# A change to a kernel

A Trainium2 kernel in raw Bass. Each change is traced through the code before it is run; then its result is given, and at the end why.

## The inputs

From the reference program:

~~~python
kernel_name = 'mk_flamingo_gated_d4_seqx_r8_5355d6'
~~~

The reference program's inputs, by name, type and shape:

~~~text
x: float32 [2, 256, 512]
ctx_4096: float32 [2, 512, 512]
g_xattn: float32 [4]
g_ffn: float32 [4]
L0_xattn_Wq: float32 [512, 4096]
L0_xattn_Wk: float32 [512, 512]
L0_xattn_Wv: float32 [512, 512]
L0_xattn_Wo: float32 [4096, 512]
L0_ffn_W_org: float32 [512, 512]
L0_ffn_lora_down: float32 [8, 512, 64]
L0_ffn_lora_up: float32 [8, 64, 512]
L0_ffn_lora_keys: float32 [8, 128]
L0_ffn_Wq: float32 [128, 512]
L1_xattn_Wq: float32 [1536, 512]
L1_xattn_Wk: float32 [384, 512]
L1_xattn_Wv: float32 [384, 512]
L1_xattn_Wo: float32 [512, 1536]
L1_ffn_route_w: float32 [8, 512]
L1_ffn_A: float32 [8, 16, 512]
L1_ffn_Bw: float32 [8, 512, 16]
L2_xattn_Wq: float32 [512, 512]
L2_xattn_Wk: float32 [512, 128]
L2_xattn_Wv: float32 [512, 128]
L2_xattn_Wo: float32 [512, 512]
L2_ffn_gate_w: float32 [1376, 512]
L2_ffn_up_w: float32 [1376, 512]
L2_ffn_down_w: float32 [512, 1376]
L2_ffn_gate_a: float32 [16, 512]
L2_ffn_gate_b: float32 [1376, 16]
L2_ffn_up_a: float32 [16, 512]
L2_ffn_up_b: float32 [1376, 16]
L2_ffn_down_a: float32 [16, 1376]
L2_ffn_down_b: float32 [512, 16]
L3_xattn_x1_scale: float32 [1]
L3_xattn_x1_zp: float32 [1]
L3_xattn_x2_scale: float32 [1]
L3_xattn_x2_zp: float32 [1]
L3_ffn_w_gate: float32 [1376, 512]
L3_ffn_w_up: float32 [1376, 512]
L3_ffn_w_down: float32 [512, 1376]
~~~

## The kernel

This version passes the check below. Parts that the changes do not touch are left out, as marked.

~~~python
from contextlib import ExitStack
import concourse.bass as bass
from concourse import mybir
ALU = mybir.AluOpType
ACT = mybir.ActivationFunctionType
AX = mybir.AxisListType
F32 = mybir.dt.float32
# ... lines 8 to 13 stand in the diff
B = 2
ROWS = 512
RT = ROWS // P
CTX = 512
S = CTX + ROWS // B
VT = S // P
HI, LO = 0, 1
PAIRS = ((HI, HI), (HI, LO), (LO, HI))
FH = 1376
FT = -(-FH // P)
FPAD = FT * P
QCH = 3 * FT
MXB = 32
NQ = D // MXB
RNE = 1.5 * 2.0 ** 23
# ... lines 29 to 31 left out
class Count:
    def __init__(self, sem):
        self.sem, self.n, self.it, self.per = sem, 0, None, 0
    def enter(self, it, per):
        self.it, self.per, self.base, self.n = it, per, self.n, 0
    def leave(self, trips):
        assert self.n == self.per, (self.sem, self.n, self.per)
        self.n, self.it = self.base + trips * self.per, None
    def at(self, n):
        return n if self.it is None else self.it * self.per + (self.base + n)
    def inc(self, instruction):
        instruction.then_inc(self.sem, 1)
        self.n += 1
        return self.n
    def wait(self, engine, n=None):
        engine.wait_ge(self.sem, self.at(self.n if n is None else n))
# ... lines 48 to 54 left out
        inner, last = {}, {}
# ... lines 56 to 64 left out
        self.place = {j: i + 1 for i, j in enumerate(order)}
# ... lines 66 to 82 left out
A0 = Attention("l0", 32, 4, 128)
A1 = Attention("l1", 16, 4, 96)
TAIL_BANKS = (7, 3, 4, 5)
AHEAD = 3
def build(nc, t, out):
    with ExitStack() as ctx:
        sems = {}
        def sem(name):
            if name not in sems:
                sems[name] = ctx.enter_context(nc.semaphore(name))
            return sems[name]
        def sb(name, shape, dt=F32, scope=ctx):
            return scope.enter_context(nc.sbuf_tensor(name, shape, dt))
        ps = ctx.enter_context(nc.psum_tensor("ps", [P, 8, 512], F32))
        w3gu = nc.dram_tensor("w3gu", (2, FPAD, D), BF16, kind="Internal").ap()
        w3d = nc.dram_tensor("w3d", (D, FPAD), BF16, kind="Internal").ap()
        def bank(b, n=512, p=P):
            return ps[0:p, b, 0:n]
        ident = sb("ident", [P, P])
        x = sb("x", [P, RT, D])
        xn = sb("xn", [P, RT, D])
# ... lines 104 to 106 left out
        stat = sb("stat", [P, RT, 6])
        mv = sb("mv", [P, RT, 2])
        vare = sb("vare", [P, RT])
        rstd = sb("rstd", [P, RT])
        neghalf = sb("neghalf", [P, RT])
        one = sb("one", [P, 1])
        dve_seq = Count(sem("dve_seq"))
# ... lines 114 to 142 left out
        with ExitStack() as grp:
            sb("kept", [P, 10, 512], F32, grp)
            worg = sb("worg", [P, KT, D], F32, grp)
            down = sb("down", [P, KT, D], F32, grp)
# ... lines 147 to 157 left out
        with ExitStack() as grp:
            wa = sb("wa", [P, KT, 136], F32, grp)
            wb = sb("wb", [P, D], F32, grp)
            top = sb("top", [P, RT, 1], F32, grp)
# ... lines 162 to 189 left out
        f2gb = sb("f2gb", [32, FT, 2, P])
        f2a_raw = sb("f2a_raw", [P, KT, 32])
        wguT = sb("wguT", [P, 2, KT, FPAD], BF16)
        wdT = sb("wdT", [P, FT, D], BF16)
        identb = sb("identb", [P, P], BF16)
        amax = sb("amax", [P, 64])
        minv = sb("minv", [P, 64])
        mscale = sb("mscale", [P, 3, 64], BF16)
# ... lines 198 to 203 stand in the diff
        rowc = sb("rowc", [P, RT])
        with ExitStack() as grp:
# ... lines 206 to 213 left out
            fh = sb("fh", [P, D], F32, grp)
            f2h = sb("f2h", [P, 2, 2, D], F32R, grp)
# ... lines 216 to 229 stand in the diff
        def layer_done(v, counter, value):
            v.wait_ge(counter, value)
            v.sem_inc(sem("layer_done"), 1)
# ... lines 233 to 243 stand in the diff
            for r in range(RT):
# ... lines 245 to 259 stand in the diff
            for r in range(RT):
                if u == 0 and r == 0:
                    pe.wait_ge(sem("const"), 4)
                pe.wait_ge(sem("rows_ready"), RT * u + r + 1)
                for k in range(KT):
                    last = nc.tensor.transpose(ps[:, first + r, k * P:(k + 1) * P], xn[:, r, k * P:(k + 1) * P], ident[:])
                last.then_inc(sem("turned"), 1)
        def turn_act(a, u, plain=False):
            for r in range(RT):
                a.wait_ge(sem("turned"), RT * u + r + 1)
                to = (xTf if plain else xT[:, HI])[:, :, r * P:(r + 1) * P]
                nc.scalar.activation(to, bank(TURN_BANK.get(u, 0) + r).rearrange("p (k c) -> p k c", k=KT),
                                     ACT.Copy).then_inc(sem("xT_hi"), 1)
        def turn_dve(v, u):
            for r in range(RT):
                v.wait_ge(sem("xT_hi"), RT * u + r + 1)
                nc.vector.tensor_tensor(xT[:, LO, :, r * P:(r + 1) * P],
                                        bank(TURN_BANK.get(u, 0) + r).rearrange("p (k c) -> p k c", k=KT),
                                        xT[:, HI, :, r * P:(r + 1) * P].bitcast(F32),
                                        ALU.subtract).then_inc(sem("xT_lo"), 1)
        EXP = 0x7F800000
        def blocks(ap):
            return ap.rearrange("p (b c) -> p b c", c=MXB)
        def per_block(ap):
            return ap.unsqueeze(2).to_broadcast([ap.shape[0], ap.shape[1], MXB])
# ... lines 285 to 291 left out
        def at(it, A, name, n):
            before = A0.kv * att_per(A0)["raw" if name.startswith("raw") else name] if A is A1 else 0
            return it * att_per(A)[name] + (before + n + (name in credit))
# ... lines 295 to 298 left out
        def att_total(A):
            return at(A.kv - 1, A, "w", A.jobs)
        def over_heads(engine, A, stream, between=None):
# ... lines 302 to 308 left out
        def att_sp(sp, A):
# ... lines 310 to 314 left out
            def store_weights(it, u):
                sp.wait_ge(sem("w3_done"), A.tile(it, u) * 4 + 8)
                sp.sem_inc(sem("w3_turn"), 1)
                gate_up = w3gu.rearrange("w (f p) n -> p f w n", p=P)
                down = w3d.rearrange("(k p) (f c) -> p f k c", p=P, c=P)
# ... lines 320 to 349 left out
        def att_pool(g, A, layer_norm):
# ... lines 351 to 367 left out
            def split(it, entries):
                for j in entries:
                    w, h = A.stream[j]
                    if w in "kv":
                        dst, src = wkv[:, j, :, 0:KT * A.hd], raw[:, j % 2, 0:KT * A.hd]
                        g.wait_ge(s["kv_full"], at(it, A, "kv_full", 0))
                    elif w == "q":
                        dst, src = wq[:, h % 2, :, 0:KT * A.hd], raw[:, j % 2, 0:KT * A.hd]
                        g.wait_ge(s["w_full"], at(it, A, "w_full", A.place["Q", h - 2, 0] if h >= 2 else 0))
                    else:
                        dst, src = wo[0:A.hd, h % 2], raw[0:A.hd, j % 2, :]
# ... lines 379 to 437 left out
                def wait(name, n):
                    pe.wait_ge(s[name], at(it, A, name, n))
# ... lines 440 to 506 left out
        def kv_dst(A, part, c):
# ... lines 508 to 512 left out
            src = bank(4 + c - 3, 4 * hd).rearrange("p (j d) -> p j d", j=4)
# ... lines 514 to 518 left out
        def att_act(a, A, gate):
            s = {n: sem(f"att_{n}") for n in att_per(A)}
            hd = A.hd
            def keys_or_values(it, c, full):
                a.wait_ge(s["kv_full"], at(it, A, "kv_full", full))
                to, src = kv_dst(A, HI, c)
# ... lines 525 to 538 left out
                def wait(name, n):
                    a.wait_ge(s[name], at(it, A, name, n))
# ... lines 541 to 575 left out
        def att_dve(v, A):
            s = {n: sem(f"att_{n}") for n in att_per(A)}
            hd = A.hd
            def keys_or_values(it, c, his):
                v.wait_ge(s["kv_hi"], at(it, A, "kv_hi", his))
                to, src = kv_dst(A, LO, c)
# ... lines 582 to 625 left out
            def head(it, ahead):
                def wait(name, n):
                    v.wait_ge(s[name], at(it, A, name, n))
                for n, inner, job in A.steps:
# ... lines 630 to 639 left out
                    if 2 <= n < A.items + 2:
# ... lines 641 to 643 left out
                        nc.vector.tensor_tensor(to, ps[:, 4:6, 0:S // 2].rearrange("p a (j c) -> p a j c", j=3),
                                                hi, ALU.subtract).then_inc(s["pT"], 1)
                    if n >= 5 and n % 2 == 1:
# ... lines 647 to 649 left out
                        nc.vector.tensor_tensor(oT[0:hd, h % 2, LO, b * 256:(b + 1) * 256], bank(6, 256, hd),
                                                oT[0:hd, h % 2, HI, b * 256:(b + 1) * 256].bitcast(F32),
                                                ALU.subtract).then_inc(s["oT"], 1)
# ... lines 653 to 659 left out
                    if job:
                        work(it, job)
                    if ahead and A.items <= n < A.items + 3:
# ... lines 663 to 668 stand in the diff
                keys_or_values(0, c, c + 1)
# ... lines 670 to 673 left out
        def mlp0_sp(sp):
            sp.wait_ge(sem("layer_done"), 1)
            for dst, name in ((down, "f0_down"), (worg, "f0_worg"), (up, "f0_up"), (fwq, "f0_wq")):
                sp.dma_start(dst[:], t[name].rearrange("(k p) n -> p k n", p=P)).then_inc(sem(name), 16)
# ... lines 678 to 736 left out
        def mlp0_dve(v):
            v.wait_ge(sem("xT_hi"), RT * 2)
            nc.vector.tensor_reduce(msum[:], xTf[:].rearrange("p k (b n) -> p k b n", b=B), AX.X,
                                    ALU.add).then_inc(sem("f0_msum"), 1)
# ... lines 741 to 746 left out
            nc.vector.tensor_scalar(coef[:], soft[:, 0:8], soft[:, 10:11], None, ALU.mult).then_inc(sem("f0_coef"), 1)
# ... lines 748 to 753 left out
            for k in range(KT):
                v.wait_ge(sem("f0_h"), k + 1)
                for b in range(B):
                    nc.vector.tensor_scalar(hT[:, k, b * 256:(b + 1) * 256], ps[:, k, b * 256:(b + 1) * 256],
                                            spread[:, k, b:b + 1], None, ALU.mult).then_inc(sem("f0_hT"), 1)
# ... lines 759 to 765 stand in the diff
            sp.dma_start(wb[:], t["f1_b"]).then_inc(sem("f1_b"), 16)
# ... lines 767 to 783 left out
        def mlp1_act(a):
            a.wait_ge(sem("f1_turned"), 1)
            nc.scalar.activation(whT[:], bank(0), ACT.Copy).then_inc(sem("f1_whT"), 1)
        def mlp1_dve(v):
# ... lines 788 to 803 left out
            dve_seq.inc(nc.vector.tensor_tensor(hit[:], hit[:], top[:].to_broadcast([P, RT, 8]), ALU.mult))
            dve_seq.wait(v)
            for r in range(RT):
                nc.vector.tensor_tensor(wh[:, r, :].rearrange("p (e n) -> p e n", e=8),
                                        ps[:, 4 + r, 0:P].rearrange("p (e n) -> p e n", e=8),
                                        hit[:, r, :].unsqueeze(2).to_broadcast([P, 8, 16]),
                                        ALU.mult).then_inc(sem("f1_wh"), 1)
# ... lines 811 to 817 stand in the diff
                sp.dma_start(dst[:], t[name].rearrange("(k p) n -> p k n", p=P)).then_inc(sem(name), 16)
        def att2_pool(g):
            g.wait_ge(sem("layer_done"), 4)
# ... lines 821 to 864 left out
        def att2_pe(pe):
# ... lines 866 to 930 left out
            def rows(g, before, n):
# ... lines 932 to 1010 left out
                    a.wait_ge(sem("layer_done"), 4)
# ... lines 1012 to 1074 left out
        def att2_dve(v):
# ... lines 1076 to 1089 left out
            def rows(g):
# ... lines 1091 to 1094 left out
                nc.vector.tensor_tensor(
# ... lines 1096 to 1098 left out
                    ALU.mult).then_inc(sem("l2_rows"), 1)
# ... lines 1100 to 1102 left out
            for n in range(STEPS2):
# ... lines 1104 to 1107 left out
                if i == 2 and g:
                    rows(g - 1)
            rows(G2 - 1)
            v.wait_ge(sem("l2_rows"), G2)
            v.sem_inc(sem("rows_ready"), RT)
        def att2_out_dve(v):
# ... lines 1114 to 1122 stand in the diff
            step(nc.vector.tensor_reduce(amax[:, 0:nb], blocks(src), AX.X, ALU.max, apply_absolute_value=True))
            step(nc.vector.tensor_scalar(amax[:, 0:nb], amax[:, 0:nb], 2.0 ** -100, None, ALU.max))
            dve_seq.inc(nc.vector.tensor_scalar(minv[:, 0:nb].bitcast(U32), amax[:, 0:nb].bitcast(U32), EXP, EXP,
# ... lines 1126 to 1146 stand in the diff
            for j in range(3):
                sp.dma_start(f2raw[:, j], t["f2_w"][j]).then_inc(sem(f"f2_raw{j}"), 16)
            sp.dma_start(f2gb[:], t["f2_gb"].rearrange("j r (w n) -> r j w n", w=2)).then_inc(sem("f2_gb"), 16)
            sp.dma_start(f2a_raw[:], t["f2_a"].rearrange("(k p) n -> p k n", p=P)).then_inc(sem("f2_a"), 16)
        def mlp2_sp(sp):
            sp.wait_ge(sem("layer_done"), 5)
            sp.dma_start(f2db[:], t["f2_db"]).then_inc(sem("f2_db"), 16)
            sp.dma_start(sz[:], t["l3_sz"].partition_broadcast(P)).then_inc(sem("l3_sz"), 16)
            sp.dma_start(ctxn[:], t["ctx"].rearrange("(c p) n -> p c n", p=P)).then_inc(sem("l3_ctx"), 16)
            sp.wait_ge(sem("w3_stored"), 32 * FT + 32)
            for j in range(3, FT):
# ... lines 1158 to 1160 left out
                if j in (4, 5):
                    sp.dma_start_transpose(wguT[:, j - 4], w3gu[j - 4]).then_inc(sem("m3_wT"), 16)
                if j == 6:
                    sp.dma_start_transpose(wdT[:], w3d).then_inc(sem("m3_wT"), 16)
        def f2_loads(j):
            return j // 3 * 16 + 16
        def f2_split_lo(g, part, n):
            lo, hi = W_COLS[part]
            g.wait_ge(sem(f"f2_{part}_hi"), n + 1)
            nc.gpsimd.tensor_tensor(f2w[:, n % 2, LO, lo:hi], f2raw[:, n % 3, lo:hi],
                                    f2w[:, n % 2, HI, lo:hi].bitcast(F32), ALU.subtract).then_inc(
# ... lines 1172 to 1176 left out
        def mlp2_pool(g):
            g.wait_ge(sem("layer_done"), 5)
            nc.gpsimd.memset(identb[:], 0.0).then_inc(sem("constb"), 1)
            nc.gpsimd.memset(onesb[:], 1.0).then_inc(sem("constb"), 1)
            g.wait_ge(sem("constb"), 2)
            nc.gpsimd.affine_select(out=identb[:], in_=identb[:], compare_op=ALU.not_equal, fill=1.0, base=0,
                                    pattern=[[-1, P]], channel_multiplier=1).then_inc(sem("constb"), 1)
# ... lines 1184 to 1189 stand in the diff
            for r in range(RT):
                nc.tensor.matmul(bank(r), zeros[:, 0:P], zeros[:], start=True, stop=False)
# ... lines 1192 to 1198 left out
            def gate_up(j):
                pe.wait_ge(sem("f2_wg"), j + 1)
                for w in range(2):
                    if j:
                        pe.wait_ge(sem(("f2_g", "f2_h")[w]), j)
                    for k in range(KT):
                        for wp, xp in PAIRS:
                            nc.tensor.matmul(bank(4 + w), f2w[:, j % 2, wp, w * D + k * P:w * D + (k + 1) * P],
                                             xT[:, xp, k, :], start=(k == 0 and (wp, xp) == PAIRS[0]), stop=False)
                    if j == 0 and w == 0:
                        pe.wait_ge(sem("f2_aT"), 1)
                        pe.wait_ge(sem("f2_gb"), 16)
                    nc.tensor.matmul(bank(4 + w), f2gb[:, j, w, :], f2aT[:],
                                     start=False, stop=True).then_inc(sem(("f2_gate", "f2_up")[w]), 1)
            def down_tile(j):
# ... lines 1214 to 1219 left out
                for wp, hp in PAIRS:
                    last = nc.tensor.matmul(bank(6, 512, 16), f2w[:, j % 2, wp, 3 * D:3 * D + 16],
                                            f2h[:, j % 2, hp, :], start=False,
                                            stop=(j == FT - 1 and (wp, hp) == PAIRS[-1]))
                last.then_inc(sem("f2_down"), 1)
            gate_up(0)
# ... lines 1226 to 1232 stand in the diff
                nc.tensor.matmul(bank(r), f2daT[:, r * P:(r + 1) * P], f2db[:], start=False,
                                 stop=True).then_inc(sem("f2_out"), 1)
        def f2_split_hi(a, part, n):
# ... lines 1236 to 1242 left out
            nc.scalar.activation(f2w[:, n % 2, HI, lo:hi], f2raw[:, n % 3, lo:hi],
                                 ACT.Copy).then_inc(sem(f"f2_{part}_hi"), 1)
# ... lines 1245 to 1249 left out
        def mlp2_act(a):
            a.wait_ge(sem("f2_a"), 16)
            a.wait_ge(sem("layer_done"), 5)
            nc.scalar.activation(f2a[:, HI], f2a_raw[:], ACT.Copy).then_inc(sem("f2_a_hi"), 1)
        def mlp2_loop_act(a):
            a.wait_ge(sem("f2_aT_full"), 1)
            nc.scalar.activation(f2aT[:], bank(7, 512, 32), ACT.Copy).then_inc(sem("f2_aT"), 1)
            def exps(j):
                a.wait_ge(sem("f2_gate"), j + 1)
                nc.scalar.activation(fe[:], bank(4), ACT.Tanh, scale=0.5).then_inc(sem("f2_e"), 1)
            exps(0)
            for j in range(FT):
# ... lines 1262 to 1264 left out
                nc.scalar.activation(f2h[:, j % 2, HI], fh[:], ACT.Copy).then_inc(sem("f2_hi"), 1)
# ... lines 1266 to 1271 left out
            a.wait_ge(sem("f2_down"), FT)
            nc.scalar.activation(f2daT[:], bank(6, 512, 16), ACT.Copy).then_inc(sem("f2_daT"), 1)
        def mlp2_split_dve(v):
            v.wait_ge(sem("f2_a_hi"), 1)
            nc.vector.memset(zeros[:].bitcast(F32), 0.0)
            nc.vector.tensor_tensor(f2a[:, LO], f2a_raw[:], f2a[:, HI].bitcast(F32),
                                    ALU.subtract).then_inc(sem("f2_a_split"), 1)
        def consts3_dve(v):
            v.wait_ge(sem("l3_sz"), 16)
            two = sz[:].rearrange("p (a b) -> p a b", b=2)
            dve_seq.inc(nc.vector.reciprocal(inv[:], two[:, :, 0]))
            dve_seq.inc(nc.vector.tensor_scalar(zc[:, 0:2], two[:, :, 1], -1.0, 128.0, ALU.mult, ALU.add))
            dve_seq.inc(nc.vector.tensor_tensor(zc[:, 2:3], sz[:, 0:1], sz[:, 2:3], ALU.mult))
            dve_seq.wait(v)
# ... lines 1286 to 1291 stand in the diff
                dve_seq.inc(nc.vector.tensor_scalar(ctxn[:], ctxn[:], inv[:, 1:2], sz[:, 3:4], ALU.mult, ALU.add))
            if stage == 1:
                dve_seq.wait(v)
                dve_seq.inc(nc.vector.tensor_scalar(ctxn[:], ctxn[:], 0.0, 255.0, ALU.max, ALU.min))
            if stage == 2:
                dve_seq.wait(v)
                nc.vector.tensor_scalar(q2b[:], ctxn[:], RNE, RNE + 128.0, ALU.add, ALU.subtract).then_inc(
                    sem("l3_qctx"), 1)
        def mlp2_dve(v):
            for j in range(FT):
                v.wait_ge(sem("f2_e"), j + 1)
                nc.vector.scalar_tensor_tensor(fs[:], fe[:], 1.0, bank(4), ALU.add,
                                               ALU.mult).then_inc(sem("f2_g"), 1)
                v.wait_ge(sem("f2_g"), j + 1)
                v.wait_ge(sem("f2_up"), j + 1)
                nc.vector.scalar_tensor_tensor(fh[:], fs[:], 0.5, bank(5), ALU.mult,
                                               ALU.mult).then_inc(sem("f2_h"), 1)
                v.wait_ge(sem("f2_hi"), j + 1)
                nc.vector.tensor_tensor(f2h[:, j % 2, LO], fh[:], f2h[:, j % 2, HI].bitcast(F32),
# ... lines 1311 to 1400 stand in the diff
                for j in range(FT):
                    last = nc.tensor.transpose(ps[:, 6 + j // 8, :].bitcast(BF16)[:, (j % 8) * P:(j % 8 + 1) * P],
                                               hq[:, r % 2, j * P:(j + 1) * P], identb[:])
                last.then_inc(sem("m3_hturned"), 1)
                pe.wait_ge(sem("m3_hT"), 2 * r + 2)
# ... lines 1406 to 1444 stand in the diff
                                               ALU.mult).then_inc(sem("m3_g"), 1)
                v.wait_ge(sem("m3_g"), r + 1)
                v.wait_ge(sem("m3_up"), r + 1)
                nc.vector.scalar_tensor_tensor(mh[:], me[:], 0.5, flat(3), ALU.mult,
# ... lines 1449 to 1479 stand in the diff
            sp.dma_start(ctxraw[:, :, 0:CTX], context[:, :, 0:CTX]).then_inc(sem("ctx_loaded0"), 16)
            sp.dma_start(x[:], t["x"].rearrange("(r p) d -> p r d", p=P)).then_inc(sem("x_loaded"), 16)
            sp.dma_start(ctxraw[:, :, CTX:B * CTX], context[:, :, CTX:B * CTX]).then_inc(sem("ctx_loaded1"), 16)
            sp.dma_start(gates[:], t["gates"].partition_broadcast(P)).then_inc(sem("gates_loaded"), 16)
            att_sp(sp, A0)
            mlp0_sp(sp)
            att_sp(sp, A1)
            mlp1_sp(sp)
# ... lines 1488 to 1496 stand in the diff
            nc.gpsimd.memset(neghalf[:], -0.5).then_inc(sem("const"), 1)
            nc.gpsimd.memset(one[:], 1.0).then_inc(sem("const"), 1)
            g.wait_ge(sem("const"), 3)
# ... lines 1500 to 1506 stand in the diff
            mlp0_pool(g)
            att_pool(g, A1, lambda: ln_pool(g, 2))
            ln_pool(g, 3)
            att2_weights_pool(g)
            ln_pool(g, 4)
            att2_pool(g)
            att2_keys_pool(g)
            mlp2_early_pool(g)
            ln_pool(g, 5)
# ... lines 1516 to 1522 stand in the diff
            turn_pe(pe, 1)
            mlp0_pe(pe)
            att_pe(pe, A1, 2)
# ... lines 1526 to 1537 left out
        def _(a):
            for b in range(B):
                a.wait_ge(sem(f"ctx_loaded{b}"), 16)
                nc.scalar.activation(ctxT[:, HI, :, b * CTX:(b + 1) * CTX], ctxraw[:, :, b * CTX:(b + 1) * CTX],
                                     ACT.Copy).then_inc(sem("ctx_hi"), 1)
# ... lines 1543 to 1556 left out
            mlp2_early_act(a)
            turn_act(a, 5, plain=True)
# ... lines 1559 to 1566 stand in the diff
            def split_context(b):
                cols = slice(b * CTX, (b + 1) * CTX)
                v.wait_ge(sem("ctx_hi"), b + 1)
                nc.vector.tensor_tensor(ctxT[:, LO, :, cols], ctxraw[:, :, cols], ctxT[:, HI, :, cols].bitcast(F32),
# ... lines 1571 to 1605 stand in the diff
        d = w.shape[1] // n
        return w.reshape(KT, P, n, d).transpose(2, 1, 0, 3).reshape(n, P, KT * d)
    a = {k: np.asarray(v) for k, v in i.items()}
    def pad(w):
        z = np.zeros(w.shape[:-1] + (FPAD,), w.dtype)
# ... lines 1611 to 1614 left out
    def rows(w):
# ... lines 1616 to 1668 left out
~~~

## The check

Each version is built for the chip and then run in the instruction-level simulator with its race detector on. The run must end, and the outputs must be finite and agree with the reference within bounds. A version can fail by a data race, a semaphore race, a deadlock, NaN or inf, wrong values, a read of memory that it has not written, or a refusal by the build. The simulator fills memory that was never written with NaN and refuses most reads of bytes that still belong to an earlier tile.

## Change 1, to the kernel above

~~~diff
--- before.py
+++ after.py
@@ -8,6 +8,7 @@
 F32R = mybir.dt.float32r
 BF16 = mybir.dt.bfloat16
 U32 = mybir.dt.uint32
+F8 = mybir.dt.float8e4
 P = 128
 D = 512
 KT = D // P
@@ -198,6 +199,7 @@
         sz = sb("sz", [P, 4])
         inv = sb("inv", [P, 2])
         zc = sb("zc", [P, 4])
+        zs = sb("zs", [P, 4])
         q2b = sb("q2b", [P, 2 * KT, D], BF16)
         q1b = sb("q1b", [P, RT, D], BF16)
         onesb = sb("onesb", [P, P], BF16)
@@ -216,14 +218,11 @@
         with ExitStack() as grp:
             q1T = sb("q1T", [P, KT, ROWS], BF16, grp)
             colc = sb("colc", [P, B, D], F32, grp)
-            lin = sb("lin", [P, D], F32, grp)
             xqT = sb("xqT", [P, KT, ROWS], BF16, grp)
             me = sb("me", [P, FPAD], F32, grp)
             mh = sb("mh", [P, FPAD], F32, grp)
-            mx2_a = sb("mx2_a", [P, 2, FPAD], F32, grp)
-            mx2_t = sb("mx2_t", [P, 2, FPAD], F32, grp)
-            mx3_a = sb("mx3_a", [P, D], F32, grp)
-            mx3_t = sb("mx3_t", [P, D], F32, grp)
+            h8 = sb("h8", [P, FPAD], F8, grp)
+            x8 = sb("x8", [P, D], F8, grp)
             hq = sb("hq", [P, 2, FPAD], BF16, grp)
             hqT = sb("hqT", [P, FT, P], BF16, grp)
         block = ctx.enter_context(nc.Block())
@@ -233,11 +232,8 @@
         def add_to_x(r, b, gate, counter):
             nc.vector.scalar_tensor_tensor(x[:, r, :], bank(b), tg[:, gate:gate + 1], x[:, r, :],
                                            ALU.mult, ALU.add).then_inc(counter, 1)
-        def ln_dve(v, s):
-            if s == 0:
-                v.wait_ge(sem("x_loaded"), 16)
-            else:
-                v.wait_ge(sem("layer_done"), s)
+        def ln_first_dve(v):
+            v.wait_ge(sem("x_loaded"), 16)
             for r in range(RT):
                 dve_seq.inc(nc.vector.bn_stats(stat[:, r, :], x[:, r, :]))
             dve_seq.wait(v)
@@ -245,15 +241,39 @@
                 dve_seq.inc(nc.vector.bn_aggr(mv[:, r, :], stat[:, r, :]))
             dve_seq.wait(v)
             nc.vector.tensor_scalar(vare[:], mv[:, :, 1], 1e-5, None, ALU.add).then_inc(sem("ln_var"), 1)
-            v.wait_ge(sem("ln_rstd"), s + 1)
+            v.wait_ge(sem("ln_rstd"), 1)
             for r in range(RT):
                 nc.vector.tensor_scalar(xn[:, r, :], x[:, r, :], mv[:, r, 0:1], rstd[:, r:r + 1],
                                         ALU.subtract, ALU.mult).then_inc(sem("rows_ready"), 1)
+        def ln_row(s, r):
+            return 1 + RT * (s - 1) + r + 1
+        def ln_row_variance(v, s, r, counter, value):
+            v.wait_ge(counter, value)
+            dve_seq.inc(nc.vector.bn_stats(stat[:, r, :], x[:, r, :]))
+            dve_seq.wait(v)
+            dve_seq.inc(nc.vector.bn_aggr(mv[:, r, :], stat[:, r, :]))
+            dve_seq.wait(v)
+            nc.vector.tensor_scalar(vare[:, r:r + 1], mv[:, r, 1:2], 1e-5, None, ALU.add).then_inc(sem("ln_var"), 1)
+        def ln_row_out(v, s, r):
+            v.wait_ge(sem("ln_rstd"), ln_row(s, r))
+            nc.vector.tensor_scalar(xn[:, r, :], x[:, r, :], mv[:, r, 0:1], rstd[:, r:r + 1],
+                                    ALU.subtract, ALU.mult).then_inc(sem("rows_ready"), 1)
+        def ln_row_dve(v, s, r, counter, value):
+            ln_row_variance(v, s, r, counter, value)
+            if r:
+                ln_row_out(v, s, r - 1)
+            if r == RT - 1:
+                layer_done(v, counter, value)
+                ln_row_out(v, s, r)
+        def ln_first_pool(g):
+            g.wait_ge(sem("ln_var"), 1)
+            g.wait_ge(sem("const"), 4)
+            nc.gpsimd.tensor_tensor(rstd[:], vare[:], neghalf[:], ALU.pow).then_inc(sem("ln_rstd"), 1)
         def ln_pool(g, s):
-            g.wait_ge(sem("ln_var"), s + 1)
-            if s == 0:
-                g.wait_ge(sem("const"), 4)
-            nc.gpsimd.tensor_tensor(rstd[:], vare[:], neghalf[:], ALU.pow).then_inc(sem("ln_rstd"), 1)
+            for r in range(RT):
+                g.wait_ge(sem("ln_var"), ln_row(s, r))
+                nc.gpsimd.tensor_tensor(rstd[:, r:r + 1], vare[:, r:r + 1], neghalf[:, r:r + 1],
+                                        ALU.pow).then_inc(sem("ln_rstd"), 1)
         TURN_BANK = {0: 4, 2: 4, 4: 4}
         def turn_pe(pe, u):
             first = TURN_BANK.get(u, 0)
@@ -663,6 +683,8 @@
                         keys_or_values(it + 1, n - A.items, n - A.items + 1)
                 for job in A.tail:
                     work(it, job, TAIL_BANKS[job[2]])
+                    if not ahead:
+                        ln_row_dve(v, 1 if A is A0 else 3, job[2], s["w"], at(it, A, "w", A.place[job]))
                 if ahead:
                     values(it + 1)
             for c in range(3):
@@ -759,7 +781,7 @@
             for r in range(RT):
                 v.wait_ge(sem("f0_out"), r + 1)
                 add_to_x(r, 4 + r, 1, sem("added"))
-            layer_done(v, sem("added"), 1 * RT)
+                ln_row_dve(v, 2, r, sem("added"), 0 * RT + r + 1)
         def mlp1_sp(sp):
             sp.wait_ge(sem("layer_done"), 3)
             sp.dma_start(wa[:], t["f1_a"].rearrange("(k p) n -> p k n", p=P)).then_inc(sem("f1_a"), 16)
@@ -811,7 +833,7 @@
             for r in range(RT):
                 v.wait_ge(sem("f1_out"), r + 1)
                 add_to_x(r, 4 + r, 3, sem("added"))
-            layer_done(v, sem("added"), 2 * RT)
+                ln_row_dve(v, 4, r, sem("added"), 1 * RT + r + 1)
         def att2_sp(sp):
             sp.wait_ge(sem("layer_done"), 3)
             for dst, name in ((l2wkv_raw, "l2_wkv"), (l2wq_raw, "l2_wq"), (l2wo, "l2_wo")):
@@ -1114,9 +1136,11 @@
             for r in range(RT):
                 v.wait_ge(sem("l2_out"), r + 1)
                 add_to_x(r, 4 + r, 4, sem("added"))
-            layer_done(v, sem("added"), 3 * RT)
-        def mx_scale(v, src, mbits, y, a, slot=0):
+                ln_row_dve(v, 5, r, sem("added"), 2 * RT + r + 1)
+        SHIFT = 6
+        def mx_fp6(v, out, src, q8, slot):
             nb = src.shape[1] // MXB
+            top = 7.5 * 2.0 ** -SHIFT
             def step(ins):
                 dve_seq.inc(ins)
                 dve_seq.wait(v)
@@ -1126,21 +1150,12 @@
                                                 ALU.bitwise_and, ALU.bitwise_xor))
             step(nc.vector.tensor_scalar(amax[:, 0:nb].bitcast(U32), amax[:, 0:nb].bitcast(U32), EXP, None,
                                          ALU.bitwise_and))
-            dve_seq.inc(nc.vector.tensor_scalar(mscale[:, slot, 0:nb], amax[:, 0:nb], 0.25, None, ALU.mult))
-            step(nc.vector.scalar_tensor_tensor(blocks(y), blocks(src), 2.0, per_block(minv[:, 0:nb]), ALU.mult,
+            dve_seq.inc(nc.vector.tensor_scalar(mscale[:, slot, 0:nb], amax[:, 0:nb], 0.25 * 2.0 ** SHIFT, None,
                                                 ALU.mult))
-            step(nc.vector.tensor_scalar(a.bitcast(U32), y.bitcast(U32), EXP, None, ALU.bitwise_and))
-            return nc.vector.tensor_scalar(a, a, 1.0, RNE * 2.0 ** -mbits, ALU.max, ALU.mult)
-        def mx_round(engine, q, y, a, seq, waits):
-            seq.inc(engine.tensor_tensor(y, y, a, ALU.add))
-            seq.wait(waits)
-            return engine.tensor_tensor(q, y, a, ALU.subtract)
-        def mx_finish(v, q, mbits, slot=0):
-            top = (2.0 - 2.0 ** -mbits) * 4.0
-            dve_seq.inc(nc.vector.tensor_scalar(q, q, top, -top, ALU.min, ALU.max))
-            dve_seq.wait(v)
-            return nc.vector.tensor_tensor(blocks(q), blocks(q), per_block(mscale[:, slot, 0:q.shape[1] // MXB]),
-                                           ALU.mult)
+            step(nc.vector.scalar_tensor_tensor(blocks(q8), blocks(src), 2.0 ** (1 - SHIFT), per_block(minv[:, 0:nb]),
+                                                ALU.mult, ALU.mult, saturate=False))
+            step(nc.vector.tensor_scalar(q8, q8, top, -top, ALU.min, ALU.max, saturate=False))
+            return nc.vector.tensor_tensor(blocks(out), blocks(q8), per_block(mscale[:, slot, 0:nb]), ALU.mult)
         W_COLS = {"wg": (0, 2 * D), "wd": (2 * D, 3 * D + 16)}
         def mlp2_early_sp(sp):
             sp.wait_ge(sem("l2_kv_full"), 4)
@@ -1184,6 +1199,14 @@
             for n in range(2, FT):
                 f2_split_lo(g, "wg", n)
                 f2_split_lo(g, "wd", n)
+        col_banks = (7, 4)
+        def att3_columns_pe(pe, b):
+            pe.wait_ge(sem("l3_qctx"), 1)
+            pe.wait_ge(sem("f2_aT"), 1)
+            for k in range(KT):
+                last = nc.tensor.matmul(bank(col_banks[b]), onesb[:], q2b[:, KT * b + k, :], start=(k == 0),
+                                        stop=(k == KT - 1))
+            last.then_inc(sem("l3_col"), 1)
         def mlp2_pe(pe):
             pe.wait_ge(sem("f2_a_split"), 1)
             pe.wait_ge(sem("xT_lo"), 4 * RT)
@@ -1226,7 +1249,10 @@
             for j in range(1, FT):
                 gate_up(j)
                 down_tile(j - 1)
+            att3_columns_pe(pe, 0)
             down_tile(FT - 1)
+            pe.wait_ge(sem("f2_g"), FT)
+            att3_columns_pe(pe, 1)
             pe.wait_ge(sem("f2_daT"), 1)
             pe.wait_ge(sem("f2_db"), 16)
             for r in range(RT):
@@ -1286,6 +1312,8 @@
             dve_seq.inc(nc.vector.tensor_tensor(zc[:, 2:3], zc[:, 2:3], tg[:, 6:7], ALU.mult))
             dve_seq.inc(nc.vector.tensor_scalar(zc[:, 3:4], zc[:, 0:1], zc[:, 1:2], float(D), ALU.mult, ALU.mult))
             dve_seq.wait(v)
+            dve_seq.inc(nc.vector.tensor_scalar(zs[:], zc[:], zc[:, 2:3], None, ALU.mult))
+            dve_seq.wait(v)
         def quantise_context(v, stage):
             if stage == 0:
                 v.wait_ge(sem("l3_ctx"), 16)
@@ -1311,90 +1339,95 @@
                                         ALU.subtract).then_inc(sem("f2_lo"), 1)
                 if 2 <= j < 5:
                     quantise_context(v, j - 2)
+            for b in range(B):
+                v.wait_ge(sem("l3_col"), b + 1)
+                nc.vector.tensor_scalar(colc[:, b, :], bank(col_banks[b]), zs[:, 0:1], None,
+                                        ALU.mult).then_inc(sem("l3_colc"), 1)
+            def quantise_row(r):
+                ln_row_out(v, 6, r)
+                v.wait_ge(sem("rows_ready"), RT * 7 + r + 1)
+                dve_seq.inc(nc.vector.tensor_scalar(xn[:, r, :], xn[:, r, :], inv[:, 0:1], sz[:, 1:2],
+                                                    ALU.mult, ALU.add))
+                dve_seq.wait(v)
+                dve_seq.inc(nc.vector.tensor_scalar(xn[:, r, :], xn[:, r, :], 0.0, 255.0, ALU.max, ALU.min))
+                dve_seq.wait(v)
+                nc.vector.tensor_scalar(q1b[:, r, :], xn[:, r, :], RNE, RNE + 128.0, ALU.add,
+                                        ALU.subtract).then_inc(sem("l3_q1"), 1)
             for r in range(RT):
                 v.wait_ge(sem("f2_out"), r + 1)
                 add_to_x(r, r, 5, sem("added"))
+                ln_row_variance(v, 6, r, sem("added"), 3 * RT + r + 1)
+                if r:
+                    quantise_row(r - 1)
             layer_done(v, sem("added"), 4 * RT)
+            quantise_row(RT - 1)
         out_banks = (6, 7, 4, 5)
+        def row_sum(r, n=1):
+            return ps[:, 3, 256 + 2 * r:256 + 2 * r + n]
         def att3_pe(pe):
-            pe.wait_ge(sem("l3_qctx"), 1)
-            pe.wait_ge(sem("layer_done"), 6)
-            for b in range(B):
-                for k in range(KT):
-                    last = nc.tensor.matmul(bank(4 + b), onesb[:], q2b[:, KT * b + k, :], start=(k == 0),
-                                            stop=(k == KT - 1))
-                last.then_inc(sem("l3_col"), 1)
-            pe.wait_ge(sem("l3_q1"), 1)
-            for r in range(RT):
+            def turn(r):
+                pe.wait_ge(sem("l3_q1"), r + 1)
                 for k in range(KT):
                     last = nc.tensor.transpose(bank(r, 256).bitcast(BF16)[:, k * P:(k + 1) * P],
                                                q1b[:, r, k * P:(k + 1) * P], identb[:])
                 last.then_inc(sem("b_turned"), 1)
-            for r in range(RT):
+            def product(r):
                 pe.wait_ge(sem("b_T"), r + 1)
-                if r == 2:
-                    pe.wait_ge(sem("l3_colc"), 2)
+                for k in range(KT):
+                    last = nc.tensor.matmul(row_sum(r, 2), q1T[:, k, r * P:(r + 1) * P], onesb[:, 0:2],
+                                            start=(k == 0), stop=(k == KT - 1))
+                last.then_inc(sem("l3_sum"), 1)
+                if r < 3:
+                    pe.wait_ge(sem("l3_colc"), min(r, 2))
                 for k in range(KT):
                     last = nc.tensor.matmul(bank(out_banks[r]), q1T[:, k, r * P:(r + 1) * P],
                                             q2b[:, KT * (r // 2) + k, :], start=(k == 0), stop=(k == KT - 1))
                 last.then_inc(sem("l3_out"), 1)
-        def turn_b_act(a, u, dst):
-            for r in range(RT):
-                a.wait_ge(sem("b_turned"), RT * u + r + 1)
-                nc.scalar.activation(dst[:, :, r * P:(r + 1) * P],
-                                     bank(r, 256).bitcast(BF16).rearrange("p (k c) -> p k c", k=KT),
-                                     ACT.Copy).then_inc(sem("b_T"), 1)
-        def att3_dve(v):
-            for b in range(B):
-                v.wait_ge(sem("l3_col"), b + 1)
-                nc.vector.tensor_scalar(colc[:, b, :], bank(4 + b), zc[:, 0:1], None,
-                                        ALU.mult).then_inc(sem("l3_colc"), 1)
-            v.wait_ge(sem("rows_ready"), RT * 8)
-            dve_seq.inc(nc.vector.tensor_scalar(xn[:], xn[:], inv[:, 0:1], sz[:, 1:2], ALU.mult, ALU.add))
+            pe.wait_ge(sem("layer_done"), 6)
+            turn(0)
+            for r in range(RT):
+                if r + 1 < RT:
+                    turn(r + 1)
+                product(r)
+        def turn_b_act(a, r):
+            a.wait_ge(sem("b_turned"), r + 1)
+            nc.scalar.activation(q1T[:, :, r * P:(r + 1) * P],
+                                 bank(r, 256).bitcast(BF16).rearrange("p (k c) -> p k c", k=KT),
+                                 ACT.Copy).then_inc(sem("b_T"), 1)
+        def att3_dve_row(v, r):
+            v.wait_ge(sem("l3_sum"), r + 1)
+            dve_seq.inc(nc.vector.tensor_scalar(rowc[:, r:r + 1], row_sum(r), zs[:, 1:2], zs[:, 3:4], ALU.mult, ALU.add))
             dve_seq.wait(v)
-            dve_seq.inc(nc.vector.tensor_scalar(xn[:], xn[:], 0.0, 255.0, ALU.max, ALU.min))
+            dve_seq.inc(nc.vector.scalar_tensor_tensor(x[:, r, :], colc[:, r // 2, :], rowc[:, r:r + 1], x[:, r, :],
+                                                       ALU.add, ALU.add))
+            v.wait_ge(sem("l3_out"), r + 1)
             dve_seq.wait(v)
-            nc.vector.tensor_scalar(q1b[:], xn[:], RNE, RNE + 128.0, ALU.add, ALU.subtract).then_inc(sem("l3_q1"), 1)
-            v.wait_ge(sem("l3_q1"), 1)
-            dve_seq.inc(nc.vector.tensor_reduce(rowc[:], q1b[:], AX.X, ALU.add))
-            dve_seq.wait(v)
-            dve_seq.inc(nc.vector.tensor_scalar(rowc[:], rowc[:], zc[:, 1:2], zc[:, 3:4], ALU.mult, ALU.add))
-            v.wait_ge(sem("l3_colc"), 2)
-            for r in range(RT):
-                v.wait_ge(sem("l3_out"), r + 1)
-                dve_seq.wait(v)
-                dve_seq.inc(nc.vector.tensor_tensor(lin[:], bank(out_banks[r]), colc[:, r // 2, :], ALU.add))
-                dve_seq.wait(v)
-                dve_seq.inc(nc.vector.tensor_scalar(lin[:], lin[:], rowc[:, r:r + 1], zc[:, 2:3], ALU.add, ALU.mult))
-                dve_seq.wait(v)
-                dve_seq.inc(nc.vector.tensor_tensor(x[:, r, :], lin[:], x[:, r, :], ALU.add))
-            layer_done(v, dve_seq.sem, dve_seq.n)
+            nc.vector.scalar_tensor_tensor(x[:, r, :], bank(out_banks[r]), zc[:, 2:3], x[:, r, :], ALU.mult,
+                                           ALU.add).then_inc(sem("l3_added"), 1)
+            ln_row_variance(v, 7, r, sem("l3_added"), r + 1)
         def flat(b, n=FPAD):
             return ps[:, b:b + 3, :].rearrange("p a c -> p (a c)")[:, 0:n]
         def mlp3_pe(pe):
-            for r in range(RT):
+            def turn(r):
                 pe.wait_ge(sem("m3_xq"), r + 1)
                 for k in range(KT):
-                    last = nc.tensor.transpose(bank(r, 256).bitcast(BF16)[:, k * P:(k + 1) * P],
+                    last = nc.tensor.transpose(bank(6, 256).bitcast(BF16)[:, k * P:(k + 1) * P],
                                                q1b[:, r, k * P:(k + 1) * P], identb[:])
-                last.then_inc(sem("b_turned"), 1)
+                last.then_inc(sem("m3_xturned"), 1)
             def gate_up(r):
-                pe.wait_ge(sem("b_T"), 2 * RT)
+                pe.wait_ge(sem("m3_xT"), r + 1)
                 for w in range(2):
                     if r:
                         pe.wait_ge(sem(("m3_g", "m3_h")[w]), r)
+                    elif w:
+                        pe.wait_ge(sem("l3_added"), RT)
                     for lo in range(0, FPAD, 512):
                         hi = min(lo + 512, FPAD)
                         for k in range(KT):
                             last = nc.tensor.matmul(flat(3 * w)[:, lo:hi], xqT[:, k, r * P:(r + 1) * P],
                                                     wguT[:, w, k, lo:hi], start=(k == 0), stop=(k == KT - 1))
                     last.then_inc(sem(("m3_gate", "m3_up")[w]), 1)
-            pe.wait_ge(sem("m3_wT"), 3 * 16)
-            gate_up(0)
-            gate_up(1)
-            for r in range(RT):
-                if r + 2 < RT:
-                    gate_up(r + 2)
+            def down(r):
                 pe.wait_ge(sem("m3_hq"), r + 1)
                 if r:
                     pe.wait_ge(sem("m3_added"), r)
@@ -1406,39 +1439,44 @@
                 for j in range(FT):
                     last = nc.tensor.matmul(bank(7), hqT[:, j, :], wdT[:, j, :], start=(j == 0), stop=(j == FT - 1))
                 last.then_inc(sem("m3_out"), 1)
+            pe.wait_ge(sem("m3_wT"), 3 * 16)
+            turn(0)
+            gate_up(0)
+            turn(1)
+            gate_up(1)
+            for r in range(RT):
+                down(r)
+                if r + 2 < RT:
+                    turn(r + 2)
+                    gate_up(r + 2)
         def mlp3_act(a):
+            def turned(r):
+                a.wait_ge(sem("m3_xturned"), r + 1)
+                nc.scalar.activation(xqT[:, :, r * P:(r + 1) * P],
+                                     bank(6, 256).bitcast(BF16).rearrange("p (k c) -> p k c", k=KT),
+                                     ACT.Copy).then_inc(sem("m3_xT"), 1)
             def exps(r):
                 a.wait_ge(sem("m3_gate"), r + 1)
+                if r:
+                    a.wait_ge(sem("m3_h"), r)
                 nc.scalar.activation(me[:], flat(0), ACT.Tanh, scale=0.5).then_inc(sem("m3_e"), 1)
+            turned(0)
             exps(0)
-            a.wait_ge(sem("m3_h"), 1)
+            turned(1)
             exps(1)
             for r in range(RT):
-                if r + 2 < RT:
-                    a.wait_ge(sem("m3_h"), r + 2)
-                    exps(r + 2)
                 a.wait_ge(sem("m3_hturned"), r + 1)
                 for b, lo, hi in ((6, 0, 8), (7, 8, FT)):
                     nc.scalar.activation(hqT[:, lo:hi, :].rearrange("p j c -> p (j c)"),
                                          ps[:, b, :].bitcast(BF16)[:, 0:(hi - lo) * P],
                                          ACT.Copy).then_inc(sem("m3_hT"), 1)
-        def mlp3_pool(g):
-            rounding = Count(sem("m3_hrounding"))
-            for r in range(RT - 1):
-                g.wait_ge(sem("m3_hscaled"), r + 1)
-                if r >= 2:
-                    g.wait_ge(sem("m3_hturned"), r - 1)
-                mx_round(nc.gpsimd, hq[:, r % 2], mx2_t[:, r % 2], mx2_a[:, r % 2], rounding,
-                         g).then_inc(sem("m3_hrounded"), 1)
-        def mlp3_dve(v):
-            v.wait_ge(sem("b_turned"), RT)
-            def quantise_rows(r):
-                v.wait_ge(sem("rows_ready"), RT * 9)
-                dve_seq.inc(mx_scale(v, xn[:, r, :], 3, mx3_t[:], mx3_a[:], 2))
-                dve_seq.wait(v)
-                dve_seq.inc(mx_round(nc.vector, q1b[:, r, :], mx3_t[:], mx3_a[:], dve_seq, v))
-                dve_seq.wait(v)
-                mx_finish(v, q1b[:, r, :], 3, 2).then_inc(sem("m3_xq"), 1)
+                if r + 2 < RT:
+                    turned(r + 2)
+                    exps(r + 2)
+        def layer3_dve(v):
+            def quantise_row(r):
+                v.wait_ge(sem("rows_ready"), RT * 8 + r + 1)
+                mx_fp6(v, q1b[:, r, :], xn[:, r, :], x8[:], 2).then_inc(sem("m3_xq"), 1)
             def hidden(r):
                 v.wait_ge(sem("m3_e"), r + 1)
                 nc.vector.scalar_tensor_tensor(me[:], me[:], 1.0, flat(0), ALU.add,
@@ -1449,31 +1487,31 @@
                                                ALU.mult).then_inc(sem("m3_h"), 1)
                 v.wait_ge(sem("m3_h"), r + 1)
                 if r >= 2:
-                    v.wait_ge(sem("m3_hrounded"), r - 1)
-                mx_scale(v, mh[:], 3, mx2_t[:, r % 2], mx2_a[:, r % 2], r % 2).then_inc(sem("m3_hscaled"), 1)
-            def quantised(r):
-                if r < RT - 1:
-                    v.wait_ge(sem("m3_hrounded"), r + 1)
-                else:
-                    v.wait_ge(sem("m3_hscaled"), RT)
                     v.wait_ge(sem("m3_hturned"), r - 1)
-                    dve_seq.inc(mx_round(nc.vector, hq[:, r % 2], mx2_t[:, r % 2], mx2_a[:, r % 2], dve_seq, v))
-                    dve_seq.wait(v)
-                mx_finish(v, hq[:, r % 2], 3, r % 2).then_inc(sem("m3_hq"), 1)
+                mx_fp6(v, hq[:, r % 2], mh[:], h8[:], r % 2).then_inc(sem("m3_hq"), 1)
             def add(r):
                 v.wait_ge(sem("m3_out"), r + 1)
                 add_to_x(r, 7, 7, sem("m3_added"))
-            for r in range(RT):
-                quantise_rows(r)
+            att3_dve_row(v, 0)
+            att3_dve_row(v, 1)
+            ln_row_out(v, 7, 0)
+            quantise_row(0)
+            att3_dve_row(v, 2)
+            ln_row_out(v, 7, 1)
+            att3_dve_row(v, 3)
+            ln_row_out(v, 7, 2)
+            ln_row_out(v, 7, 3)
+            quantise_row(1)
             hidden(0)
-            for r in range(RT):
-                if r + 1 < RT:
-                    hidden(r + 1)
-                quantised(r)
-                if r:
-                    add(r - 1)
-            add(RT - 1)
-            layer_done(v, sem("m3_added"), RT)
+            quantise_row(2)
+            hidden(1)
+            add(0)
+            quantise_row(3)
+            hidden(2)
+            add(1)
+            hidden(3)
+            add(2)
+            add(3)
         @block.sync
         def _(sp):
             context = t["ctxT"].rearrange("(k p) n -> p k n", p=P)
@@ -1488,9 +1526,11 @@
             att2_sp(sp)
             mlp2_early_sp(sp)
             mlp2_sp(sp)
-            sp.wait_ge(sem("layer_done"), 8)
-            sp.dma_start(out.rearrange("(r p) d -> p r d", p=P), x[:]).then_inc(sem("stored"), 16)
-            sp.wait_ge(sem("stored"), 16)
+            rows = out.rearrange("(r p) d -> p r d", p=P)
+            for r in range(RT):
+                sp.wait_ge(sem("m3_added"), r + 1)
+                sp.dma_start(rows[:, r, :], x[:, r, :]).then_inc(sem("stored"), 16)
+            sp.wait_ge(sem("stored"), RT * 16)
         @block.gpsimd
         def _(g):
             nc.gpsimd.memset(ident[:], 0.0).then_inc(sem("const"), 1)
@@ -1500,7 +1540,7 @@
             nc.gpsimd.affine_select(out=ident[:], in_=ident[:], compare_op=ALU.not_equal, fill=1.0, base=0,
                                     pattern=[[-1, P]], channel_multiplier=1).then_inc(sem("const"), 1)
             def before_output_weights():
-                ln_pool(g, 0)
+                ln_first_pool(g)
                 g.wait_ge(sem("ctx_split"), 2)
             att_pool(g, A0, before_output_weights)
             ln_pool(g, 1)
@@ -1516,7 +1556,6 @@
             mlp2_pool(g)
             ln_pool(g, 6)
             ln_pool(g, 7)
-            mlp3_pool(g)
         @block.tensor
         def _(pe):
             att_pe(pe, A0, 0)
@@ -1559,8 +1598,8 @@
             mlp2_act(a)
             turn_act(a, 6)
             mlp2_loop_act(a)
-            turn_b_act(a, 0, q1T)
-            turn_b_act(a, 1, xqT)
+            for r in range(RT):
+                turn_b_act(a, r)
             mlp3_act(a)
         @block.vector
         def _(v):
@@ -1571,35 +1610,25 @@
                                         ALU.subtract).then_inc(sem("ctx_split"), 1)
             credits(v, "vector", A0)
             split_context(0)
-            ln_dve(v, 0)
+            ln_first_dve(v)
             split_context(1)
             turn_dve(v, 0)
             v.wait_ge(sem("gates_ready"), 1)
             v.wait_ge(sem("ctx_split"), 2)
             att_dve(v, A0)
-            layer_done(v, sem("att_w"), att_total(A0))
-            ln_dve(v, 1)
             mlp0_dve(v)
-            ln_dve(v, 2)
             turn_dve(v, 2)
             att_dve(v, A1)
-            layer_done(v, sem("att_w"), att_total(A1))
-            ln_dve(v, 3)
             mlp1_dve(v)
-            ln_dve(v, 4)
             att2_kv_dve(v)
             turn_dve(v, 4)
             att2_dve(v)
             att2_out_dve(v)
-            ln_dve(v, 5)
             mlp2_split_dve(v)
             consts3_dve(v)
             turn_dve(v, 6)
             mlp2_dve(v)
-            ln_dve(v, 6)
-            att3_dve(v)
-            ln_dve(v, 7)
-            mlp3_dve(v)
+            layer3_dve(v)
 def layouts(i):
     import numpy as np
     def per_head(w, n):
~~~

### Trace

1. Hunks in order.
- Adds the dtype `F8`, the tile `zs` [P,4], and `h8`/`x8` in the last group. Drops `lin` and the `mx2_*`/`mx3_*` tiles.
- Layer norm goes per row: `ln_row*`, with `ln_pool` doing four pows. Touches `stat`, `mv`, `vare`, `rstd`, `ln_var`, `ln_rstd` and `rows_ready`.
- The attention tail, mlp0, mlp1 and att2 output call `ln_row_dve`, which now holds `layer_done`.
- `mx_fp6` replaces scale/round/finish and goes through an fp8 tile.
- `att3_columns_pe` moves the column sums into the end of mlp2, on banks 7 and 4.
- `consts3_dve` forms `zs`. `mlp2_dve` writes `colc` and quantises rows.
- `att3_pe` alternates `turn` and `product`. Row sums go to bank 3 from column 256, on the new semaphore `l3_sum`. `att3_dve_row` is new.
- mlp3 turns x through bank 6 with `m3_xturned`/`m3_xT`. The Pool part is gone.
- Output is stored per row, and the call lists are adapted.

2. Do the norm counts agree? `ln_row(s, r)` = 1+4(s-1)+r+1. For s=1, r=0 that is 2, for s=4, r=2 it is 16, and for s=7, r=3 it is 29. The first norm gives 1 and each later row gives 1, in the order s=1..7. Pool waits for exactly these. `ln_row_out(r-1)` follows the variance of row r, and row 3's output follows `layer_done`, so neither engine waits on the other's future. These counts close.

3. `rows_ready`: 4 from the first norm, then 8, 12, 16 and 20 for s=1..4. `v.sem_inc(sem("rows_ready"), RT)` gives 24, s=5 gives 28, s=6 gives 32 and s=7 gives 36. `RT * 7 + r + 1` is 29..32 and `RT * 8 + r + 1` is 33..36. Both match.

4. Can an early turn overwrite a bank still in use? For u=1 and u=3 the turn starts at bank 0. Tail rows use banks 7, 3, 4 and 5. The turn of row 3 into bank 3 needs the last `rows_ready`, which comes after every tail add. For u=2 and u=4, bank 4+r is read by `add_to_x(r, 4 + r, ...)` before row r is ready. The order of `A.tail` lies in omitted lines. Nothing printed contradicts rows 0..3.

5. Is `mx_fp6` the same rounding? The old step was 1/8 for magnitudes up to 2 and 1/2 in [4,8), clipped at 7.5. Scaled by 2^-6, [1,2) begins at 2^-6 and an fp8e4 step there is 2^-9, which is 1/8 unscaled. Below that the subnormals keep the same step. In [4,8) the step is 2^-7, which is 1/2. `top` is 7.5 scaled, and `mscale` carries 64. The arithmetic agrees.

6. Columns: bank 7 waits for `f2_aT`. Bank 4 waits for `f2_g` at 11, so DVE's reads of the last gate are done, and ACT's Tanh preceded them. `q2b` is complete at j=4 through `l3_qctx`. `onesb` is written by Pool before its later splits, which the PE has waited for. `colc` shares addresses with the mlp2 group. Its bytes at offset 4096..8191 fall under tiles declared in omitted lines, so whether `f2daT` or `f2db` lies there cannot be settled here.

7. Algebra of layer 3: the old form was (out + z0·col + z1·row + z3)·z2. The new one adds `colc` with zs0, `rowc` with zs1 and zs3, and out with z2. These are equal.

8. `att3_pe` by hand. The issue order is turn(0), turn(1), product(0), turn(2), product(1), turn(3), product(2), product(3). `turn(3)` writes `bank(3, 256)`, and `row_sum(r)` is `ps[:, 3, 256 + 2 * r...]`, so both use bank 3 on all quadrants. Does anything keep the engines apart?
- product(1) sends its row sum with `last.then_inc(sem("l3_sum"), 1)`, making 2. DVE may then run `tensor_scalar(rowc[:, 1:2], row_sum(1), ...)` from bank 3.
- The PE goes on with the output of row 1 and then turn(3). Its only wait is `pe.wait_ge(sem("l3_q1"), r + 1)`, at 4. DVE gave that in `mlp2_dve`, before `layer3_dve`. No wait names the DVE read of row_sum(1).
- Likewise row_sum(0): product(1) waits for `b_T` at 2 and writes bank 3. `b_T` comes from ACT and `l3_colc` was complete earlier. DVE's read of row_sum(0) is not ordered before it.

9. The ACT side of bank 3. turn(3) ends with `b_turned` at 4 and ACT reads `bank(3, 256)` for row 3. The PE continues with product(2), whose wait is `b_T` at 3, the copy of row 2. It then writes `row_sum(2)` in bank 3. ACT's copy of row 3 gives `b_T` = 4, which only product(3) waits for. So the ACT read of bank 3 and the PE write of bank 3 both start just after turn(3), with nothing between them.

10. Do disjoint columns save it? The Trainium skill's PSUM page says two engines on one bank and quadrant collide whatever the address, with disjoint columns measured, and that guarding must go by bank and quadrant. The 256-column offset therefore does not separate the accesses. The fp32 values themselves do not overlap, so accumulation is not disturbed: each row sum's group closes before another start in that bank.

11. mlp3: the bank 6 turn waits for `m3_xq`, after DVE read out bank 6. turn(1) follows `m3_xT` at 1 through gate_up(0). Banks 3..5 wait for `l3_added` at 4. DVE's order of hidden(0), quantise_row(2), hidden(1), add(0), quantise_row(3) feeds down(0), turn(2), down(1), turn(3) with no cycle. `hidden(2)` waits for `m3_hturned` at 1, enough for slot 0 of `hq`.

12. Store: each row waits for `m3_added`, the last writer of x row r. The final wait is 64 for four DMAs. This closes.

13. Weighing. Counts, algebra, fp8 rounding and wait cycles hold. The fault met is bank 3 in layer 3: PE row-sum and transpose writes are unordered against DVE and ACT reads of the same bank. The unseen placement of `colc` would also give a race if it failed. The forecast is a PSUM bank conflict. The remaining doubt is whether the detector goes by bank or by bytes.

Verdict before the run: it fails with a data race (chance of passing: 30 in 100).

### Result

The version failed with a data race.

~~~text
PsumBankConflict: PSUM bank conflict (core 0): DVE READ(ps) and the earlier PE WRITE(ps) both use PSUM bank 3, partitions 0-31, and nothing orders them: the earlier instruction is PE instruction #7450 and engine DVE is only synchronized with PE instructions through #7438.
Prior Instruction I-7550 :  PE Matmult out=[dt.float32@ps_set+1794:[[4096, 128], [1, 2]]] in=[dt.bfloat16@onesb_set:[[128, 128], [1, 2]], dt.bfloat16@q1T_set+1664:[[2048, 128], [1, 128]]] start_tensor_calc=False stop_tensor_calc=True tile_size=(128, 128) tile_position=(0, 0)  update:S[l3_sum]++1
Current Instruction I-11656 : DVE TensorScalarPtr wait:S[l3_sum]>=1 out=[dt.float32@rowc_set:[[4, 128], [1, 1]]] in=[dt.float32@ps_set+1792:[[4096, 128], [1, 1]], dt.float32@zs_set+1:[[4, 128], [1, 1]], dt.float32@zs_set+3:[[4, 128], [1, 1]]] op0=AluOpType.mult reverse0=False op1=AluOpType.add reverse1=False apply_transpose=False is_tensor_scalar_addr=False is_scalar_tensor_tensor=False is_tensor_tensor_scan=False negate_second_output=False  update:S[dve_seq]++1
~~~

## Trying a fix

Steps 8 and 9 found it. Offset 1794 is bank 3, column 258: `row_sum(1)` written by PE #7450, against DVE's `row_sum(0)` read, synchronized only through #7438. Giving each row sum its own turn bank cures both steps; `gate_up(0)` must then await DVE's row 2 read.

~~~diff
--- before.py
+++ after.py
@@ -1364,5 +1364,5 @@
         out_banks = (6, 7, 4, 5)
         def row_sum(r, n=1):
-            return ps[:, 3, 256 + 2 * r:256 + 2 * r + n]
+            return ps[:, r, 256:256 + n]
         def att3_pe(pe):
             def turn(r):
@@ -1420,6 +1420,6 @@
                     if r:
                         pe.wait_ge(sem(("m3_g", "m3_h")[w]), r)
-                    elif w:
-                        pe.wait_ge(sem("l3_added"), RT)
+                    else:
+                        pe.wait_ge(sem("l3_added"), RT - 1 + w)
                     for lo in range(0, FPAD, 512):
                         hi = min(lo + 512, FPAD)
~~~

`b_T` at r + 1 orders ACT's read of bank r before its row sum, and no other row uses that bank. `l3_added` at 3 covers DVE's read in bank 2 before `gate_up(0)`, and at 4 the read in bank 3. All products precede these waits, so no cycle arises. The remaining risk is a later fault in the fp8 quantisation or mlp3 that the conflict hid; a pass is likely. Chance of passing: 83 in 100.

The patched version passed the check.

The pass confirms that one bank per row, with `gate_up(0)` held back, clears the reported conflict and step 9's pair; the patched version was not run on a chip, and neither hunk was tested alone. It cures the fault and keeps the per-row sums. It gives up some overlap: the gate half of `gate_up(0)` now waits for row 2's last add to `x`, although DVE's earlier read of `row_sum(2)` would suffice.

## Why change 1 failed

The rule is the one that step 10 takes from the PSUM page: order is owed per bank and quadrant, whatever the columns. Before the change, `rowc` came from a `tensor_reduce` over `q1b` in SBUF, so in layer 3 no sum was put beside the transposes of bank 3. A run on a chip could go wrong: by that page, overlap raises `PSUM_COLLISION` and mostly gives the reader wrong data (not run).

The trace in hindsight. Step 8's third bullet decided it. One false phrase stands in step 8: "Its only wait is" `l3_q1` at 4. Between the row 1 sum and turn(3), PE also waits for `l3_colc` at 1, a count reached in `mlp2_dve`, so it orders nothing. The result settles step 13's doubt: the detector goes by bank. Step 9's ACT pair and step 8's `turn(3)` pair were not reported. The patched version has neither, since rows 1 and 2 sum in banks 1 and 2. The `colc` doubt of step 6 rested on left-out lines; the patched version keeps that write and passed. Step 4 also rested on omitted lines, the order of `A.tail`.

To carry over. When small per-row results are packed into spare columns of one PSUM bank, check that any two accesses by different engines to the same quadrant of that bank are ordered, directly or through other waits, since disjoint columns do not separate them.
